# Pairwise bilinear interaction in raw Bass: resident weights, four rotating two-bank PSUM slots, interleaved row-half matmuls, look-ahead transposes and hand-written semaphores on five engines

A Trainium2 kernel in raw Bass, reviewed for correctness before it was run.

## The reference

~~~python
import numpy as np
import jax
import jax.numpy as jnp
def _softmax(x, axis=-1):
    return jax.nn.softmax(x, axis=axis)
def _gelu(x):
    return jax.nn.gelu(x, approximate=True)
def _silu(x):
    return jax.nn.silu(x)
def _sigmoid(x):
    return jax.nn.sigmoid(x)
def _layernorm(x, axis=-1, eps=1e-5):
    m = jnp.mean(x, axis=axis, keepdims=True)
    v = jnp.var(x, axis=axis, keepdims=True)
    return (x - m) / jnp.sqrt(v + eps)
def _scatter_add(tgt, idx, src, axis=0):
    return tgt.at[idx].add(src)
def _segment_sum(src, seg, n):
    return jax.ops.segment_sum(src, seg, n)
kernel_name = 'mk_rec_standalone_d1_rec_89bba4'
def setup_inputs(seed: int = 0):
    np.random.seed(seed)
    _w = jnp.asarray
    def _rec_inputs():
        import jax
        import jax.numpy as jnp
        _rk = jax.random.key(seed)
        r_x = -0.000153849 + 1.00027 * jax.random.normal(jax.random.fold_in(_rk, 1), (4096, 24, 64), jnp.float32)
        return r_x
    r_x = _rec_inputs()
    def _L0_rec_setup():
        import jax, jax.numpy as jnp
        import numpy as np
        import itertools
        FIELD_NUM = 24
        def _pair_idx(field_num):
            pairs = np.array(list(itertools.combinations(range(field_num), 2)), dtype=np.int32)
            return (pairs[:, 0], pairs[:, 1])
        key = jax.random.key(seed)
        k1, k2 = jax.random.split(key)
        B, F, E = (4096, FIELD_NUM, 64)
        P = F * (F - 1) // 2
        x = jax.random.normal(k1, (B, F, E), dtype=jnp.float32)
        W = jax.random.normal(k2, (P, E, E), dtype=jnp.float32) * 0.05
        return {'x': x, 'W': W}
    _L0_rec_all = _L0_rec_setup()
    _L0_rec_in = {k: v for k, v in _L0_rec_all.items() if k in ('W', )}
    del _L0_rec_all
    return {
        "r_x": r_x,
        "L0_rec_W": _L0_rec_in["W"],
    }
def reference(r_x, L0_rec_W):
    import jax
    import jax.numpy as jnp
    def _L0_rec_ref(x, W):
        import jax, jax.numpy as jnp
        import numpy as np
        import itertools
        FIELD_NUM = 24
        def _pair_idx(field_num):
            pairs = np.array(list(itertools.combinations(range(field_num), 2)), dtype=np.int32)
            return (pairs[:, 0], pairs[:, 1])
        i_idx, j_idx = _pair_idx(x.shape[1])
        xi = x[:, i_idx, :]
        xj = x[:, j_idx, :]
        return jnp.einsum('bpe,pef->bpf', xi, W) * xj
    y = _L0_rec_ref(r_x, L0_rec_W)
    return y
_drawn_inputs = setup_inputs
def setup_inputs(seed=0):
    import zlib
    import numpy as np
    out = dict(_drawn_inputs(seed))
    spreads = {}
    factors = {}
    for name, (base, spread) in spreads.items():
        noise = np.random.default_rng([zlib.crc32(name.encode()), seed]).standard_normal(out[name].shape)
        drawn = base * np.exp(spread * noise) if base else spread * noise
        out[name] = jnp.asarray(drawn.astype(out[name].dtype))
    for name, factor in factors.items():
        out[name] = (out[name] * factor).astype(out[name].dtype)
    return out
~~~

## The kernel

A first version; none has passed the check yet.

The kernel computes (x_i W_ij) * x_j for all 276 field pairs, with batch tiles of 128 rows and all weights resident in SBUF. Even fields sit on partitions 0-63 and odd fields on 64-127, so the two fields of a couple feed different row halves of the PE array, and their matmuls alternate bank by bank. PSUM is split into four two-bank slots shared by products and by the next tile's transposes. ScalarE evacuates the transposes and prefetches x, VectorE multiplies each product by x_j into SBUF, and SP stores seven column chunks per tile.

~~~python
import concourse.bass as bass
from concourse import mybir
from contextlib import ExitStack
P = 128
BANK = 512
SLOT_BANKS = 2
SLOTS = 4
def pairwise_bilinear(nc, x, w, out):
    fp32 = mybir.dt.float32
    ALU = mybir.AluOpType
    B, F, E = x.shape
    TILES = B // P
    LAST = TILES // 2 - 1
    PAIRS = F * (F - 1) // 2
    FIRST_PAIR = [i * (2 * F - i - 1) // 2 for i in range(F)]
    BANK_PAIRS = BANK // E
    SLOT_PAIRS = SLOT_BANKS * BANK_PAIRS
    COUPLES = F // 2
    def partners(i):
        return F - 1 - i
    w_col = [E * sum(partners(h) for h in range(i % 2, i, 2)) for i in range(F)]
    W_COLS = E * sum(partners(h) for h in range(0, F, 2))
    TRANSPOSES = [(0, 8), (8, COUPLES - 8)]
    TRANSPOSE_AFTER = 4
    steps = []
    for k in range(COUPLES):
        halves = []
        for i in (2 * k, 2 * k + 1):
            n = -(-partners(i) // SLOT_PAIRS)
            cut = [partners(i) * c // n for c in range(n + 1)] if n else [0]
            halves.append([(k, i, a, b - a) for a, b in zip(cut, cut[1:])])
        while halves[0] or halves[1]:
            steps.append([half.pop(0) for half in halves if half])
        if k == TRANSPOSE_AFTER:
            steps.append("transposes")
    order = []
    products = []
    for step in steps:
        if step == "transposes":
            order += [("transpose", n) for n in range(len(TRANSPOSES))]
        else:
            for piece in step:
                order.append(("product", len(products)))
                products.append(piece)
    USES, PRODUCTS, EVACS = len(order), len(products), len(TRANSPOSES)
    assert USES % SLOTS == 0
    CHUNKS = [(0, 1), (1, 2), (2, 3), (3, 4), (4, 5), (5, 7), (7, COUPLES)]
    chunk_of = {k: c for c, (k0, k1) in enumerate(CHUNKS) for k in range(k0, k1)}
    chunk_end = [max(n for n, p in enumerate(products) if p[0] < k1) + 1 for _, k1 in CHUNKS]
    chunk_cols = [(FIRST_PAIR[2 * k0] * E, (FIRST_PAIR[2 * k1] if k1 < COUPLES else PAIRS) * E)
                  for k0, k1 in CHUNKS]
    x_tiles = x.rearrange("(c h p) f e -> c h p (f e)", h=2, p=P)
    out_tiles = out.rearrange("(c h p) q e -> c h p (q e)", h=2, p=P)
    with ExitStack() as ctx:
        def sb(name, shape):
            return ctx.enter_context(nc.sbuf_tensor(name, shape, fp32))
        def sem(name):
            return ctx.enter_context(nc.semaphore(name))
        w_sb = sb("w_sb", [P, W_COLS])
        x_sb = [sb(f"x_sb{h}", [P, F * E]) for h in range(2)]
        xt_sb = [sb(f"xt_sb{h}", [P, COUPLES * P]) for h in range(2)]
        out_sb = [sb(f"out_sb{h}", [P, PAIRS * E]) for h in range(2)]
        identity = sb("identity", [P, P])
        slots = [ctx.enter_context(nc.psum_tensor(f"slot{s}", [P, SLOT_BANKS * BANK], fp32)) for s in range(SLOTS)]
        zeroed = sem("zeroed")
        identity_ready = sem("identity_ready")
        w_loaded = [sem(f"w_loaded{k}") for k in range(COUPLES)]
        x_loaded = [sem(f"x_loaded{h}") for h in range(2)]
        transposes_ready = sem("transposes_ready")
        xt_ready = sem("xt_ready")
        product_ready = sem("product_ready")
        scaled = sem("scaled")
        stored = [[sem(f"stored{h}_{c}") for c in range(len(CHUNKS))] for h in range(2)]
        block = ctx.enter_context(nc.Block())
        def all_couples(eng, couple_of_tiles):
            couple_of_tiles(0, True, False)
            with eng.Fori(1, LAST) as c:
                couple_of_tiles(c, False, False)
            couple_of_tiles(LAST, False, True)
        @block.gpsimd
        def _(pool):
            nc.gpsimd.memset(identity[:], 0.0).then_inc(zeroed, 1)
            pool.wait_ge(zeroed, 1)
            nc.gpsimd.affine_select(out=identity[:], in_=identity[:], compare_op=ALU.not_equal, fill=1.0, base=0,
                                    pattern=[[-1, P]], channel_multiplier=1).then_inc(identity_ready, 1)
        @block.sync
        def _(sp):
            sp.dma_start(x_sb[0][:], x_tiles[0, 0]).then_inc(x_loaded[0], 16)
            for i in range(F - 1):
                rows = slice(E * (i % 2), E * (i % 2) + E)
                cols = slice(w_col[i], w_col[i] + partners(i) * E)
                sp.dma_start(w_sb[rows, cols].rearrange("e (q f) -> e q f", f=E),
                             w[FIRST_PAIR[i]:FIRST_PAIR[i] + partners(i)].rearrange("q e f -> e q f")
                             ).then_inc(w_loaded[i // 2], 16)
            def store(c, first, last):
                for h in range(2):
                    for n, (a, b) in enumerate(chunk_cols):
                        sp.wait_ge(scaled, (c * 2 + h) * PRODUCTS + chunk_end[n])
                        sp.dma_start(out_tiles[c, h, :, a:b], out_sb[h][:, a:b]).then_inc(stored[h][n], 16)
            all_couples(sp, store)
            for h in range(2):
                for n in range(len(CHUNKS)):
                    sp.wait_ge(stored[h][n], 16 * (TILES // 2))
        @block.scalar
        def _(act):
            act.dma_start(x_sb[1][:], x_tiles[0, 1]).then_inc(x_loaded[1], 16)
            def evacuate(c, h):
                for n, (k0, kn) in enumerate(TRANSPOSES):
                    use = order.index(("transpose", n))
                    act.wait_ge(transposes_ready, (c * 2 + h) * EVACS + n + 1)
                    nc.scalar.copy(xt_sb[h][:, k0 * P:(k0 + kn) * P],
                                   slots[use % SLOTS][:, 0:kn * P]).then_inc(xt_ready, 1)
            def x_ahead(c, first, last):
                for h in range(2):
                    if not (last and h == 1):
                        evacuate(c + h, 1 - h)
                    if not last:
                        act.wait_ge(scaled, (c * 2 + h + 1) * PRODUCTS)
                        act.dma_start(x_sb[h][:], x_tiles[c + 1, h]).then_inc(x_loaded[h], 16)
            evacuate(0, 0)
            all_couples(act, x_ahead)
        @block.tensor
        def _(pe):
            def transpose(c, h, n):
                use = order.index(("transpose", n))
                k0, kn = TRANSPOSES[n]
                for k in range(k0, k0 + kn):
                    last = nc.tensor.transpose(slots[use % SLOTS][:, (k - k0) * P:(k - k0 + 1) * P],
                                               x_sb[h][:, k * P:(k + 1) * P], identity[:])
                last.then_inc(transposes_ready, 1)
            def slot_free(use, c, h, first):
                tile = c * 2 + h
                before = use - SLOTS
                if before < 0:
                    if first and h == 0:
                        return
                    tile, before = tile - 1, before + USES
                kind, n = order[before]
                if kind == "product":
                    pe.wait_ge(scaled, tile * PRODUCTS + n + 1)
                else:
                    pe.wait_ge(xt_ready, (tile + 1) * EVACS + n + 1)
            def tile_products(c, h, first, last):
                pe.wait_ge(xt_ready, (c * 2 + h + 1) * EVACS)
                use = 0
                for step in steps:
                    if step == "transposes":
                        if last and h == 1:
                            use += EVACS
                            continue
                        pe.wait_ge(x_loaded[1 - h], 16 * (c + h + 1))
                        for n in range(EVACS):
                            slot_free(use, c, h, first)
                            transpose(c + h, 1 - h, n)
                            use += 1
                        continue
                    if first and h == 0 and step[0][2] == 0:
                        k = step[0][0]
                        pe.wait_ge(w_loaded[k], 16 * sum(i < F - 1 for i in (2 * k, 2 * k + 1)))
                    for n in range(len(step)):
                        slot_free(use + n, c, h, first)
                    for bank in range(SLOT_BANKS):
                        for n, (k, i, j0, jn) in enumerate(step):
                            a, b = bank * BANK_PAIRS, min((bank + 1) * BANK_PAIRS, jn)
                            if a >= b:
                                continue
                            rows = slice(E * (i % 2), E * (i % 2) + E)
                            done = nc.tensor.matmul(slots[(use + n) % SLOTS][:, a * E:b * E],
                                                    xt_sb[h][rows, k * P:(k + 1) * P],
                                                    w_sb[rows, w_col[i] + (j0 + a) * E:w_col[i] + (j0 + b) * E],
                                                    start=True, stop=True)
                            if b == jn:
                                done.then_inc(product_ready, 1)
                    use += len(step)
            pe.wait_ge(identity_ready, 1)
            pe.wait_ge(x_loaded[0], 16)
            for n in range(EVACS):
                transpose(0, 0, n)
            def couple(c, first, last):
                for h in range(2):
                    tile_products(c, h, first, last)
            all_couples(pe, couple)
        @block.vector
        def _(dve):
            def couple(c, first, last):
                for h in range(2):
                    dve.wait_ge(x_loaded[h], 16 * (c + 1))
                    for n, (k, i, j0, jn) in enumerate(products):
                        chunk = chunk_of[k]
                        if not first and (n == 0 or chunk_of[products[n - 1][0]] != chunk):
                            dve.wait_ge(stored[h][chunk], 16 * c)
                        dve.wait_ge(product_ready, (c * 2 + h) * PRODUCTS + n + 1)
                        use = order.index(("product", n))
                        o = (FIRST_PAIR[i] + j0) * E
                        xj = (i + 1 + j0) * E
                        nc.vector.tensor_tensor(out_sb[h][:, o:o + jn * E], slots[use % SLOTS][:, 0:jn * E],
                                                x_sb[h][:, xj:xj + jn * E], ALU.mult).then_inc(scaled, 1)
            all_couples(dve, couple)
def kernel(r_x, L0_rec_W):
    import numpy as np
    import concourse.bacc as bacc
    from concourse.bass_utils import run_bass_kernel_spmd
    x = np.ascontiguousarray(r_x)
    w = np.ascontiguousarray(L0_rec_W)
    B, F, E = x.shape
    fp32 = mybir.dt.float32
    nc = bacc.Bacc("TRN2", target_bir_lowering=False, num_devices=1)
    x_dram = nc.dram_tensor("x_dram", x.shape, fp32, kind="ExternalInput").ap()
    w_dram = nc.dram_tensor("w_dram", w.shape, fp32, kind="ExternalInput").ap()
    out_dram = nc.dram_tensor("out_dram", (B, F * (F - 1) // 2, E), fp32, kind="ExternalOutput").ap()
    pairwise_bilinear(nc, x_dram, w_dram, out_dram)
    result = run_bass_kernel_spmd(nc, [{"x_dram": x, "w_dram": w}], core_ids=[0])
    return result.results[0]["out_dram"]
~~~

## The check

The check is the build for the chip, then a run in the instruction-level simulator with its race detector on. The run must end, and the outputs must be finite and agree with the reference within bounds. The ways it can end:

A. it passes
B. a data race: two accesses to the same memory (SBUF, PSUM or DRAM) that nothing orders, a PSUM bank conflict among them
C. a semaphore race: a wait that different increments can meet, or an increment or clear that is not ordered with a wait and can change what the wait sees
D. deadlock or hang: instructions wait on each other for ever, whether the build finds the cycle, the simulator stops, or the run times out
E. NaN or inf turns up in an output or on the way
F. wrong values: finite, but they differ from the reference by more than the check allows
G. a read of memory that was never written or still holds another tile's data, or an access out of bounds
H. the build refuses the kernel: no space, an operand or instruction that the hardware rules do not allow, or a check of the builder such as low-precision accumulation
I. the chip stops the program with an error

## The review, before the run

**Counts.** Fields 0 to 6 have more than 16 partners and are cut in two. This gives 30 products per tile; with two transposes `USES` is 32 and the assert holds. Products 0-16 take uses 0-16, the transposes take uses 17 and 18, and products 17-29 take uses 19-31.

**product_ready (PE to VectorE): least trusted.** VectorE waits for `(c * 2 + h) * PRODUCTS + n + 1`, so it assumes that increments arrive in product order. PE issues bank 0 of both pieces, then bank 1, and increments at `if b == jn`. A piece of at most 8 pairs ends in bank 0; a longer one ends in bank 1. The order holds only if the first piece never ends in a later bank than the second.

Piece lengths per step:
- k=0: (11,11), (12,11)
- k=1: (10,10), (11,10)
- k=2: (9,9), (10,9)
- k=3: (8,16), (9)
- k=4: (15,14); k=5: (13,12); k=6: (11,10)
- k=7: (9,8)
- k=8 onward: both at most 7

Step k=7 (fields 14 and 15) breaks the rule:
- The bank 0 matmul of field 14 has b=8 and jn=9, so it does not increment.
- The bank 0 matmul of field 15 has b=8 and jn=8, so it increments.
- Only then does field 14 write pair 8 into bank 1 of its slot.

Field 14 is product 21 at use 23, slot 3. Its VectorE wait is met by field 15's increment. VectorE may then read `slots[3][:, 0:576]` while PE still has to write columns 512-575. Nothing orders that read with that write, and they share a PSUM bank and quadrants. This occurs in every tile, starting with the unrolled first one. There PE is likely paced by the weight loads, so VectorE is probably already waiting.

**xt_ready on the last tile.** The final tile skips its transposes with `use += EVACS`, but `slot_free` does not know this. At k=6, use 21 gives before=17, a transpose, so PE waits for `(tile + 1) * EVACS + n + 1` = 32*2+1 = 65. ScalarE increments 2 + 15*4 + 2 = 64 times. The wait is never met, so a run that gets that far hangs. This is tile 31; the race above is met in tile 0.

**Checked and found safe.**
- First-tile slots: the opening transposes use slots 1 and 2, and `pe.wait_ge(xt_ready, ...)` covers their reuse.
- Other slot reuse: `scaled` or `xt_ready` indices match the previous occupant.
- x_sb: reload waits for `scaled` of the whole tile; the transposes precede it through xt_ready and product_ready.
- xt_sb: rewritten after `transposes_ready`, which follows the older matmuls in PE order.
- out_sb: `stored[h][chunk] >= 16 * c` guards rewriting, with one store in flight per semaphore.
- w_loaded: 32 per couple, 16 for the last; the wait asks for the full sum.
- Identity: memset and affine_select are separated by `zeroed`.
- Row tiles: the two concurrent halves write different slots. The Trainium skill's PSUM page makes different row tiles in one bank a collision, and this layout avoids it.
- Each matmul stays within one bank; `tensor_tensor` has one PSUM input.
- SBUF: 203,264 bytes per partition, under the roughly 208 KiB the skill's SBUF page gives. PSUM: exactly eight banks.
- Indices: FIRST_PAIR, w_col, xj and chunk_cols agree with the reference order. Unwritten w_sb columns are never read.
- Numerics: fp32 throughout, with no accumulation across matmuls.

**Which comes first.** Both faults are definite on paper. The unordered PSUM read is reached 31 tiles before the hang, so a detector that reports as it goes stops there. The hang wins only if races are reported at the end, or if the detector depends on timing and VectorE lags.

Chances: A 1%, B 64%, C 1%, D 28%, E 0.5%, F 2%, G 1%, H 2%, I 0.5%.

Forecast: B.

## The result

The version failed with a data race.

~~~text
PsumBankConflict: PSUM bank conflict (core 0): DVE READ(slot3) and the earlier PE WRITE(slot3) both use PSUM bank 7, partitions 0-31, and nothing orders them: the earlier instruction is PE instruction #68 and engine DVE is only synchronized with PE instructions through #67. Two engines may not access one 2048-byte PSUM bank within the same 32-partition quadrant at the same time, reads included and whether or not their bytes overlap (here partitions 0-127 on PE and 0-127 on DVE): the bank is one single-ported RAM per partition and the hardware does not arbitrate. On trn2 the NEFF runs to completion and NRT reports TRAINIUM_NC_ERROR_TYPE_PSUM_COLLISION (NRT_EXEC_COMPLETED_WITH_ERR, code 1004), a colliding read can return corrupted data and a colliding Activation or DVE write is mostly dropped; measured for every pairing of a PE write, an Activation read or write and a DVE read or write in one block, clean across quadrants and across banks. Order the two with a semaphore wait, or put them on different banks. (neuron-cc's scheduler fences such pairs, in a pass concourse does not run; Tile serializes the accesses to each PSUM bank.)
Prior Instruction I-458 :  PE Matmult out=[dt.float32@slot3_set+512:[[1024, 128], [1, 64]]] in=[dt.float32@w_sb_set+8128:[[9216, 64], [1, 64]], dt.float32@xt_sb0_set+896:[[1536, 64], [1, 128]]] start_tensor_calc=True stop_tensor_calc=True tile_size=(64, 128) tile_position=(0, 0)  update:S[product_ready]++1
Current Instruction I-1154 : DVE TensorTensor wait:S[product_ready]>=22 out=[dt.float32@out_sb0_set+14784:[[17664, 128], [1, 576]]] in=[dt.float32@slot3_set:[[1024, 128], [1, 576]], dt.float32@x_sb0_set+960:[[1536, 128], [1, 576]]] op=AluOpType.mult  update:S[scaled]++1
~~~

## The repair

A later version passed the same check. Against the failing version:

~~~diff
--- before.py
+++ after.py
@@ -30,7 +30,8 @@
             cut = [partners(i) * c // n for c in range(n + 1)] if n else [0]
             halves.append([(k, i, a, b - a) for a, b in zip(cut, cut[1:])])
         while halves[0] or halves[1]:
-            steps.append([half.pop(0) for half in halves if half])
+            step = [half.pop(0) for half in halves if half]
+            steps.append(sorted(step, key=lambda piece: -(-piece[3] // BANK_PAIRS)))
         if k == TRANSPOSE_AFTER:
             steps.append("transposes")
     order = []
@@ -128,9 +129,11 @@
                     last = nc.tensor.transpose(slots[use % SLOTS][:, (k - k0) * P:(k - k0 + 1) * P],
                                                x_sb[h][:, k * P:(k + 1) * P], identity[:])
                 last.then_inc(transposes_ready, 1)
-            def slot_free(use, c, h, first):
+            def slot_free(use, c, h, first, last=False):
                 tile = c * 2 + h
                 before = use - SLOTS
+                if last and h == 1 and order[before][0] == "transpose":
+                    before -= SLOTS
                 if before < 0:
                     if first and h == 0:
                         return
@@ -158,7 +161,7 @@
                         k = step[0][0]
                         pe.wait_ge(w_loaded[k], 16 * sum(i < F - 1 for i in (2 * k, 2 * k + 1)))
                     for n in range(len(step)):
-                        slot_free(use + n, c, h, first)
+                        slot_free(use + n, c, h, first, last)
                     for bank in range(SLOT_BANKS):
                         for n, (k, i, j0, jn) in enumerate(step):
                             a, b = bank * BANK_PAIRS, min((bank + 1) * BANK_PAIRS, jn)
~~~

## Which parts matter

Each of these was run through the same check:

- only the part of the repair at lines 33 to 33 (from `steps.append([half.pop(0) for half in halves if half])`) of the failing version: deadlocked ("DeadlockException: Deadlock detected! / simulate(): machine quiescent with 7 timeline(s) still parked — deadlock: /   core 0 I-1084: parked on SemWait { wait: SyncWait { sync_type: semaphore, id: 117, ant_name: Some("xt_ready"), wait_mode: sem_ge_imm, wait_value: Some(65), wait_reg: None }, receive_overhead_ns: 12 }")
- only the part of the repair at lines 131 to 134 (from `def slot_free(use, c, h, first):`) of the failing version: failed with a data race, as before
- the repair without its part at lines 33 to 33 (from `steps.append([half.pop(0) for half in halves if half])`) of the failing version: failed with a data race, as before
- the repair without its part at lines 161 to 161 (from `slot_free(use + n, c, h, first)`) of the failing version: deadlocked ("DeadlockException: Deadlock detected! / simulate(): machine quiescent with 7 timeline(s) still parked — deadlock: /   core 0 I-1084: parked on SemWait { wait: SyncWait { sync_type: semaphore, id: 117, ant_name: Some("xt_ready"), wait_mode: sem_ge_imm, wait_value: Some(65), wait_reg: None }, receive_overhead_ns: 12 }")

## Why

**The fault.** Product completion is published in one order and awaited in another. VectorE waits for `(c * 2 + h) * PRODUCTS + n + 1`, which is right for every product only if increment n + 1 of `product_ready` in each tile belongs to product n, counting products from 0. PE issues matmuls bank by bank (`for bank in range(SLOT_BANKS):` outside `for n, (k, i, j0, jn) in enumerate(step):`) and increments at `if b == jn:`. A piece of at most 8 pairs therefore reports in the bank 0 round, and a longer one in the bank 1 round. `steps.append([half.pop(0) for half in halves if half])` always puts the even field first, whatever its length.

Only couple 7 puts a two-bank piece before a one-bank piece: field 14 has 9 partners and field 15 has 8. Fields 0 to 13 give 21 products, so field 14 is product 21 at use 23, slot 3. Counting transposes and matmuls on PE from 1, 12 opening transposes, 41 earlier product matmuls and 12 look-ahead transposes make 65. Then:

- #66: field 14, pairs 0-7, no increment.
- #67: field 15, all 8 pairs, increment to 22.
- #68: field 14, pair 8, into the second bank of slot 3, increment to 23.

**The message.** The VectorE instruction waits for `S[product_ready]>=22`, which is 0 + 21 + 1: tile 0, product 21. Its output offset 14784 is 231 * 64, the start of field 14. The wait is met by #67, so VectorE is "only synchronized with PE instructions through #67" while it reads 576 columns, including the 64 that #68 writes. This is a true read-after-write without order, reported as a conflict on bank 7. The report calls the PE write the earlier one, so it does not show that a wrong value was read; it shows that nothing forced that order.

**The cure.** The new line sorts each step by `-(-piece[3] // BANK_PAIRS)`, the number of banks a piece fills. Field 15 becomes product 21 and field 14 product 22, so field 14's wait is met only by its own last matmul. `products`, `order`, the slots and `chunk_end` all derive from `steps`, so every engine follows the new order. This cures the race rather than hiding it. The runs agree: without this line the race stays; with it alone the race is gone.

**A second fault.** With the sort alone the run deadlocks on `xt_ready` with `wait_value: Some(65)`. Only PE waits on that semaphore. In code order, PE starts tile 31 by waiting for 64, which ScalarE's final `evacuate` supplies: 2 + 15 * 4 + 2 = 64. Later in that tile PE skips the transposes with `use += EVACS`, and at use 21 (couple 6) `slot_free` computes `before` = 17, a transpose, and asks for 32 * 2 + 1 = 65. No ScalarE increment remains.

The repair's `before -= SLOTS` steps back to use 13, the real last occupant of that slot in tile 31, and the call now passes `last`. Both edits are needed: leaving out the call deadlocks as before. Leaving out only the definition was not run; the call would pass five arguments to a four-argument function. Neither edit touches the race.

**Not settled.** No run shows the values that the failing version would have produced.

## On a chip

Yes, it could do harm when VectorE has caught up with PE, since the code lets VectorE read pair 8 of field 14 before or while PE writes it. The Trainium skill's page "PSUM — Partial Sum Buffer" says that overlapping accesses by two engines to one bank and quadrant are not arbitrated: a run with such a collision completes with status 1004 and reads can return wrong data. A read that comes too early would simply be stale. This version would not complete in any case, because the wait for 65 in tile 31 is never met. How often the timing would line up on a chip is not shown.

## The review in hindsight

The review was right, and the deciding step was to state the condition first: "The order holds only if the first piece never ends in a later bank than the second." It then listed or bounded the piece lengths of every step and found "k=7: (9,8)". It named the product, the slot, the columns and the foreign increment that the tool later reported.

It also worked out the second fault, the wait for 65 against 64 increments, and ranked the two by when they are reached. The runs of parts bear out both the fault and the ranking.

One weak spot is the timing argument: "There PE is likely paced by the weight loads, so VectorE is probably already waiting" was a guess. The report lists the PE write as the earlier access, so the verdict rested on missing order and did not need VectorE to be early. The 28% left on the deadlock came partly from allowing that the detector might depend on timing.

## What to carry to other kernels

When one counting semaphore reports many results, write down the order in which the producer's code increments it and compare that with the order the consumer's index assumes, for every size of piece. Interleaving two jobs by bank or by chunk completes them out of their listed order when the one listed first fills more banks or chunks than the one after it.
When the last trip of a loop skips some work, recheck every wait whose target is computed from a schedule that still contains that work. Fixing the first fault reported can uncover another one behind it, as it did here.
